# A change to a kernel

A Trainium2 kernel in raw Bass. Each change is traced through the code before it is run; then its result is given, and at the end why.

## The inputs

From the reference program:

~~~python
kernel_name = 'mk_vit_tower_d1_tok_img256_r4_248e32'
~~~

The reference program's inputs, by name, type and shape:

~~~text
x: float32 [32, 64, 64, 64]
L0_tok_ln_q_w: float32 [64]
L0_tok_ln_q_b: float32 [64]
L0_tok_Wq: float32 [64, 64]
L0_tok_ln_kv_w: float32 [64]
L0_tok_ln_kv_b: float32 [64]
L0_tok_Wkv: float32 [128, 64]
L0_tok_proj_w: float32 [64, 64]
L0_tok_proj_b: float32 [64]
L0_attn_Wx: float32 [64, 128]
L0_attn_bx: float32 [128]
L0_attn_Wbc: float32 [64, 256]
L0_attn_bbc: float32 [256]
L0_attn_Wd: float32 [64, 128]
L0_attn_bd: float32 [128]
L0_attn_Wy: float32 [128, 64]
L0_attn_by: float32 [64]
L0_ffn_w1s: float32 [255, 64]
L0_ffn_b1s: float32 [255]
L0_ffn_w2s: float32 [255, 64, 64]
L0_ffn_b2s: float32 [255, 64]
~~~

## The kernel

This version passes the check below. Parts that the changes do not touch are left out, as marked.

~~~python
import numpy as np
import concourse.bass as bass
from concourse import mybir
from contextlib import ExitStack
F32 = mybir.dt.float32
F32R = mybir.dt.float32r
ALU = mybir.AluOpType
ACT = mybir.ActivationFunctionType
AX = mybir.AxisListType
P = 128
B, C, HW = 32, 64, 64
S = 4
TH = HW // S
TOK = TH * TH
NP = S * S
HEADS = 8
HD = C // HEADS
PIX = HW * HW
# ... lines 19 to 25 stand in the diff
        return ctx.enter_context(nc.sbuf_tensor(name, shape, dt))
    def bank(name):
        return ctx.enter_context(nc.psum_tensor(name, [P, CH], F32))
# ... lines 29 to 74 stand in the diff
            ("w_zeroed", "w_loaded", "w_masks", "w_scaled", "w_prod", "w_folded"))
        with nc.Block() as block:
            @block.sync
# ... lines 78 to 88 stand in the diff
            def _(pool):
                g = nc.gpsimd
                n = [0]
                def step(ins):
                    ins.then_inc(masks, 1)
                    n[0] += 1
                    pool.wait_ge(masks, n[0])
                def band(view, fill_outside, lo_base, lo_pat, lo_mul, hi_base, hi_pat, hi_mul):
                    step(g.affine_select(out=view, in_=view, compare_op=ALU.is_ge, fill=fill_outside, base=lo_base,
                                         pattern=lo_pat, channel_multiplier=lo_mul))
                    step(g.affine_select(out=view, in_=view, compare_op=ALU.is_ge, fill=fill_outside, base=hi_base,
                                         pattern=hi_pat, channel_multiplier=hi_mul))
                step(g.memset(avg[:, :], 1.0 / C))
                for m in range(2):
                    v = avg[:, C * m:C * m + C]
                    band(v, 0.0, -C * m, [[0, C]], 1, C * m + C - 1, [[0, C]], -1)
# ... lines 105 to 107 left out
                step(g.tensor_tensor(cen[:, :], cen[:, :], avg[:, :], ALU.subtract))
# ... lines 109 to 112 left out
                    band(v, 0.0, 0, [[-HD, 16]], 1, HD - 1, [[HD, 16]], -1)
                step(g.memset(msel[:, :, :], 0.0))
                for e in range(2):
                    for b in range(2):
                        v = msel[:, e, 16 * e + 8 * b:16 * e + 8 * b + 8]
                        step(g.memset(v, 1.0 / C))
                        band(v, 0.0, -C * b, [[0, 8]], 1, C * b + C - 1, [[0, 8]], -1)
                step(g.memset(e_f[:, :, :], 1.0))
                band(e_f[:, :, :], 0.0, 0, [[16 * HD, NCH], [1, P]], -HD, HD - 1, [[-16 * HD, NCH], [-1, P]], HD)
                step(g.memset(eps[:, :], EPS))
# ... lines 123 to 146 stand in the diff
                pe.wait_ge(masks, CENTRED)
                for i in range(3):
# ... lines 149 to 564 stand in the diff
LEVELS = 8
NT = TILES * 4
ROW = 144
UNITS = 12
def scan_and_logits(nc, ctx, A, h1, pay, lg):
    def sb(name, shape, dt=F32):
        return ctx.enter_context(nc.sbuf_tensor(name, shape, dt))
    def sem(name):
        return ctx.enter_context(nc.semaphore(name))
    w_p = sb("w_p", [P, 2, 4, N_ST])
    w_y = sb("w_y", [P, C])
# ... lines 576 to 578 left out
    avg = sb("avg2", [P, P])
    ident = sb("ident", [P, P])
    eps = sb("eps2", [P, 1])
    xc2, sq2, r2, xc3, sq3, r3 = (sb(n, [P, TOK]) for n in ("xc2", "sq2", "r2", "xc3", "sq3", "r3"))
    xn2, xn3, h2 = (sb(n, [P, 2, TOK]) for n in ("xn2", "xn3", "h2"))
    delta, mag, pos, drive, states, y = (sb(n, [P, 2 * TOK]) for n in ("delta", "mag", "pos", "drive", "states", "y"))
    decay, om = (sb(n, [P, 2, 2 * TOK]) for n in ("decay", "om"))
    def bank(name):
        return ctx.enter_context(nc.psum_tensor(name, [P, CH], F32))
    b_x, b_bc, b_d, b_l2, b_l3, b_g0, b_g1, b_y = (bank("s_" + n) for n in ("x", "bc", "d", "l2", "l3", "g0", "g1", "y"))
    zeroed, loaded, masks = (sem("w2_" + n) for n in ("zeroed", "loaded", "masks"))
    block = ctx.enter_context(nc.Block())
    LOADS, ZEROED, MASKS = 16 * 9, 4, 7
    mean2, centred2, squared2, var2, ln2, rstd2, norm2 = (sem("s2_" + n) for n in "mean centred squared var ln rstd norm".split())
    proj_b, proj_x, proj_c, proj_d = (sem("s2_proj_" + n) for n in "bxcd")
    biased, magnitude, exp_mag, log_mag, softplus, decayed, one_minus, gated, driven, scanned, gated_y, y_out, h2_ready = (sem("s2_" + n) for n in
        "biased magnitude exp_mag log_mag softplus decayed one_minus gated driven scanned gated_y y_out h2_ready".split())
    mean3, centred3, squared3, var3, ln3, rstd3, norm3 = (sem("s3_" + n) for n in "mean centred squared var ln rstd norm".split())
    h_kept, x_rows, x_kept, logits01, logits23, kept01, kept23 = (sem("s3_" + n) for n in "h_kept x_rows x_kept logits01 logits23 kept01 kept23".split())
# ... lines 598 to 610 left out
    def _(sp):
        sp.wait_ge(zeroed, 1)
        for b in range(2):
            s = slice(C * b, C * b + C)
            sp.dma_start(w_p[s, b, :, :], A["scan_weights"].rearrange("c (k n) -> c k n", k=4)).then_inc(loaded, 16)
        sp.dma_start(w_y[:, :], A["L0_attn_Wy"]).then_inc(loaded, 16)
        sp.dma_start(b1[:, 0:NODES], A["b1r"].broadcast_to([P, NODES])).then_inc(loaded, 16)
# ... lines 618 to 620 left out
        done = [0]
        def step(ins):
            ins.then_inc(masks, 1)
            done[0] += 1
            pool.wait_ge(masks, done[0])
# ... lines 626 to 631 left out
        step(g.affine_select(out=ident[:, :], in_=ident[:, :], compare_op=ALU.not_equal, fill=1.0, base=0, pattern=[[-1, P]], channel_multiplier=1))
    @block.tensor
    def _(pe):
        mm = nc.tensor.matmul
# ... lines 636 to 639 left out
        def step(k, o):
# ... lines 641 to 648 left out
            if isinstance(i, int) and i == -1:
                pe.wait_ge(loaded, LOADS)
# ... lines 651 to 658 left out
            if there(i - 1):
# ... lines 660 to 664 left out
                mm(b_l3[:, 0:TOK], avg[:, :], h2[:, 1 - q, :], start=True, stop=True).then_inc(mean3, 1)
            if there(i + 2):
                if due(i + 2):
                    pe.wait_ge(ln2, i + 2)
                mm(b_l2[:, 0:TOK], avg[:, :], h1[:, bass.ts(i + 2, TOK)], start=True, stop=True).then_inc(mean2, 1)
# ... lines 670 to 681 left out
            if there(i - 1):
                pe.wait_ge(squared3, i)
                pe.wait_ge(h_kept, i)
                mm(b_l3[:, 0:TOK], avg[:, :], sq3[:, :], start=True, stop=True).then_inc(var3, 1)
# ... lines 686 to 692 left out
            if there(i + 2):
                pe.wait_ge(squared2, i + 3)
                mm(b_l2[:, 0:TOK], avg[:, :], sq2[:, :], start=True, stop=True).then_inc(var2, 1)
# ... lines 696 to 701 left out
        pe.wait_ge(masks, MASKS)
        sweep(pe, step)
    @block.scalar
    def _(act):
        a = nc.scalar
        act.preload_act_table_set("natural_log_exp_and_others")
        act.dma_start(b_p[:, 0:4], A["scan_biases"]).then_inc(loaded, 16)
        for b in range(2):
            act.dma_start(b_p[C * b:C * b + C, 4:5], A["L0_attn_by"].rearrange("(c o) -> c o", o=1)).then_inc(loaded, 16)
        act.wait_ge(zeroed, 4)
        for b in range(2):
            act.dma_start(w1[C * b:C * b + C, b, 0:NODES], A["w1T"]).then_inc(loaded, 16)
        def step(k, o):
            i = 2 * k + o
            q = o % 2
            if there(i + 1):
                act.wait_ge(proj_d, i + 2)
                a.activation(delta[:, :], b_d[:, :], ACT.Identity, bias=b_p[:, 3:4]).then_inc(biased, 1)
# ... lines 720 to 722 left out
                a.activation(mag[:, :], mag[:, :], ACT.Exp, scale=-1.0).then_inc(exp_mag, 1)
# ... lines 724 to 817 left out
GRP = 32
# ... lines 819 to 824 left out
def paths_and_slots(nc, ctx, A, h1, pay, lg, bits, wt, gid, ident, rows_d):
    def sb(name, shape, dt=F32):
        return ctx.enter_context(nc.sbuf_tensor(name, shape, dt))
    def sem(name):
        return ctx.enter_context(nc.semaphore("t_" + name))
# ... lines 830 to 834 left out
    before = sb("before", [P, GRP, NT])
    first = sb("first", [P, GRP, NT])
# ... lines 837 to 842 left out
    slot, slot_i = sb("slot", [P, NT]), sb("slot_i", [P, NT], I32)
# ... lines 844 to 848 left out
    chosen, magnitudes, weight, steps, weights_done, consts, filled, zeroed, table = (sem(n) for n in
# ... lines 850 to 859 left out
        def step(ins):
            ins.then_inc(steps, 1)
            n[0] += 1
            v.wait_ge(steps, n[0])
# ... lines 864 to 926 left out
    def _(pe):
        mm = nc.tensor.matmul
# ... lines 929 to 946 left out
        def step(ins):
            ins.then_inc(consts, 1)
            n[0] += 1
            pool.wait_ge(consts, n[0])
# ... lines 951 to 955 left out
        step(g.affine_select(out=tri[:, :], in_=tri[:, :], compare_op=ALU.is_ge, fill=0.0, base=-1, pattern=[[1, P]], channel_multiplier=-1))
# ... lines 957 to 961 left out
        step(g.affine_select(out=ident[:, :], in_=ident[:, :], compare_op=ALU.not_equal, fill=1.0, base=0, pattern=[[-1, P]], channel_multiplier=1))
# ... lines 963 to 974 left out
    def _(sp):
# ... lines 976 to 983 left out
        for l in range(6):
            k, half = l // 2, l % 2
# ... lines 986 to 992 left out
        for half in range(2):
# ... lines 994 to 1011 left out
def mix_blocks(nc, ctx, lg, wt, gid, ident, rows_d, out_d):
    def sb(name, shape, dt=F32):
        return ctx.enter_context(nc.sbuf_tensor(name, shape, dt))
    def sem(name):
        return ctx.enter_context(nc.semaphore(name))
# ... lines 1017 to 1037 left out
    scaled, turned_a, turned_b, kept_a, kept_b, w_kept, mixed, mixed_kept, back, back_kept, ids_kept = (sem("m_" + n) for n in
# ... lines 1039 to 1056 left out
    def _(sp):
        def load(k, i):
            b = ROWS * k + i
            if due(b - ROWS + 1):
                sp.wait_ge(scaled, b - ROWS + 1)
                sp.wait_ge(turned_b, b - ROWS + 1)
                sp.wait_ge(ids_kept, b - ROWS + 1)
            src = rows_v[b, :, :] if isinstance(b, int) else rows_v[bass.ds(b, 1), :, :].rearrange("o p c -> (o p) c")
            sp.dma_start(rows[:, i, :], src).then_inc(rows_in[i], 16)
# ... lines 1066 to 1099 left out
        def step(k, j):
            m = TURN * k + j
            for h in range(2):
                if there(m):
                    b, i = 2 * m + h, 2 * j + h
                    g = act.value_load(gid[0:1, b:b + 1] if isinstance(b, int) else gid[0:1, bass.ds(b, 1)], min_val=0, max_val=GRP - 1)
                    if due(m - 1):
                        act.wait_ge(mixed, m - 1)
                    a.activation(w_cur[:, i % RING, :, :], wt[:, bass.ds(g, 1), :, :].rearrange("p o k c -> p (o k) c"), ACT.Copy).then_inc(w_kept, 1)
                    act.wait_ge(turned_a, b + 1)
                    a.activation(xsT[:, i % RING, 0:4, :], turned[h][0][:, :].rearrange("p (u n) -> p u n", u=4), ACT.Copy).then_inc(kept_a, 1)
            if there(m - 2):
                i = (2 * j - 4) % ROWS
                act.wait_ge(back, m - 1)
                q = k if j >= 2 else k - 1
                if due(q):
                    act.wait_ge(written[i], 16 * q)
                    act.wait_ge(written[i + 1], 16 * q)
                a.activation(orow[:, i:i + 2, :], rb[j % 2][:, 0:P].rearrange("p (b c) -> p b c", b=2), ACT.Copy).then_inc(back_kept, 1)
        steps_of(act, step, 2)
    @block.tensor
    def _(pe):
        mm = nc.tensor.matmul
# ... lines 1123 to 1174 left out
def program(nc, A, out):
    rows_d = nc.dram_tensor("rows_sorted", (NBLK * BLK, ROW), F32, kind="Internal").ap()
    with ExitStack() as top:
        h1 = top.enter_context(nc.sbuf_tensor("h1", [P, TILES * TOK], F32))
# ... lines 1179 to 1197 left out
def kernel(**inputs):
# ... lines 1199 to 1210 left out
    A = {n: nc.dram_tensor("in_" + n, a.shape, mybir.dt.from_np(a.dtype), kind="ExternalInput").ap() for n, a in arrays.items()}
# ... lines 1212 to 1215 left out
~~~

## The check

Each version is built for the chip and then run in the instruction-level simulator with its race detector on. The run must end, and the outputs must be finite and agree with the reference within bounds. A version can fail by a data race, a semaphore race, a deadlock, NaN or inf, wrong values, a read of memory that it has not written, or a refusal by the build. The simulator fills memory that was never written with NaN and refuses most reads of bytes that still belong to an earlier tile.

## Change 1, to the kernel above

~~~diff
--- before.py
+++ after.py
@@ -19,7 +19,7 @@
 TILES = B // 2
 CH = 512
 NCH = PIX // CH
-ORDER = [0, 2, 4, 6, 1, 3, 5, 7]
+ORDER = [0, 4, 2, 6, 1, 5, 3, 7]
 EPS = 1e-5
 def tokenizer(nc, ctx, A, h1):
     def sb(name, shape, dt=F32):
@@ -29,46 +29,46 @@
     def sem(name):
         return ctx.enter_context(nc.semaphore(name))
     x_v = A["x"].rearrange("(t b) c h w -> t (b c) (h w)", b=2)
-    x = sb("x_px", [P, 2, PIX])
-    x_hi = sb("x_hi", [P, 2, PIX], F32R)
-    x_lo = sb("x_lo", [P, 2, PIX], F32R)
-    x_sq = sb("x_sq", [P, NCH // 2, CH])
-    v_sb = sb("v_sb", [P, NCH, CH])
+    NX = 3
+    x = sb("x_px", [P, NX, PIX])
+    x_sq = sb("x_sq", [P, NCH, CH])
+    v_sb = sb("v_sb", [P, 2, NCH, CH])
     qk = sb("qk", [P, NCH, CH])
     va = sb("va", [P, NCH, CH])
+    half_px = sb("half_px", [P, TH, 2, HW])
+    quarter_px = sb("quarter_px", [P, TH, HW])
     pre1 = sb("pre1", [P, 1024])
     pre2 = sb("pre2", [P, TH, HW])
+    msq = sb("msq", [P, CH])
     rkv = sb("rkv", [P, CH])
-    sc = sb("sc", [P, CH])
-    ex = sb("ex", [P, CH])
-    a_hi = sb("a_hi", [P, CH], F32R)
-    a_lo = sb("a_lo", [P, CH], F32R)
+    a_sb = sb("a_sb", [P, CH])
     mx = sb("mx", [P, 2 * TH])
     sm = sb("sm", [P, 2 * TH])
     rc = sb("rc", [P, 2 * TH])
-    px_sum = sb("px_sum", [P, TOK])
-    q4 = sb("q4", [P, TH, HW])
+    q4 = sb("q4", [P, 2, TH, HW])
     rs2 = sb("rs2", [P, 2 * TOK])
     rq = sb("rq", [P, TOK])
     qs = sb("qs", [P, TOK])
     w_ld = sb("w_ld", [P, 4, P])
     w_sc = sb("w_sc", [P, 3, P])
-    w_hi = sb("w_hi", [P, 2, P], F32R)
-    w_lo = sb("w_lo", [P, 2, P], F32R)
+    w_kv = sb("w_kv", [P, 2, P])
+    w_out = sb("w_out", [P, P])
     gq = sb("gq", [P, P])
     vec = sb("vec", [P, 8])
     avg = sb("avg", [P, P])
+    avg_px = sb("avg_px", [P, P])
     cen = sb("cen", [P, P])
     sel = sb("sel", [P, 2, 32])
     msel = sb("msel", [P, 2, 32])
     e_f = va[:, 0:2, :].rearrange("p a (b m) -> p (a b) m", m=P)
-    e_r = sb("e_r", [P, NCH, P], F32R)
+    e_sw = sb("e_sw", [P, NCH, P])
     eps = sb("eps", [P, 1])
     b_k = [bank(f"b_k{i}") for i in range(2)]
-    b_w = [bank(f"b_w{i}") for i in range(2)]
-    b_s, b_m, b_q, b_b = bank("b_s"), bank("b_m"), bank("b_q"), bank("b_b")
-    x_in = [sem("x_in0"), sem("x_in1")]
-    LOADS, CENTRED, MASKS = 16 * 4, 8, 32
+    b_v = [bank(f"b_v{i}") for i in range(2)]
+    b_a = [bank(f"b_a{i}") for i in range(2)]
+    b_s, b_x = bank("b_s"), bank("b_x")
+    x_in = [sem(f"x_in{i}") for i in range(NX)]
+    LOADS, CENTRED, MASKS = 16 * 6, 8, 32
     with ExitStack() as wctx:
         wsem = lambda n: wctx.enter_context(nc.semaphore(n))
         zeroed, loaded, masks, scaled, prod, folded = (wsem(n) for n in
@@ -78,11 +78,15 @@
             def _(sp):
                 for b in range(2):
                     sp.dma_start(vec[C * b:C * b + C, 0:5], A["tok_vectors"]).then_inc(loaded, 16)
-                sp.wait_ge(zeroed, 1)
+                sp.dma_start(x[:, 0, :], x_v[0, :, :]).then_inc(x_in[0], 16)
+                sp.wait_ge(zeroed, 2)
                 for b in range(2):
                     s = slice(C * b, C * b + C)
-                    sp.dma_start(w_ld[s, :, s], A["tok_weights"].rearrange("c (k d) -> c k d", k=4)).then_inc(loaded, 16)
-                for t in range(2):
+                    o = slice(C * (1 - b), C * (1 - b) + C)
+                    w = A["tok_weights"].rearrange("c (k d) -> c k d", k=4)
+                    sp.dma_start(w_ld[s, :, s], w).then_inc(loaded, 16)
+                    sp.dma_start(w_out[o, s], w[:, 3, :]).then_inc(loaded, 16)
+                for t in range(1, NX):
                     sp.dma_start(x[:, t, :], x_v[t, :, :]).then_inc(x_in[t], 16)
                 sp.wait_ge(loaded, LOADS)
             @block.gpsimd
@@ -123,24 +127,24 @@
             @block.vector
             def _(v):
                 nc.vector.memset(w_ld[:, :, :], 0.0).then_inc(zeroed, 1)
+                nc.vector.memset(w_out[:, :], 0.0).then_inc(zeroed, 1)
                 v.wait_ge(loaded, LOADS)
                 v.wait_ge(masks, CENTRED)
                 for i, w in ((0, 0), (1, 2), (2, 2)):
                     nc.vector.tensor_scalar(w_sc[:, i, :], w_ld[:, i, :], vec[:, w:w + 1], None, ALU.mult).then_inc(scaled, 1)
+                nc.vector.tensor_scalar(avg_px[:, :], avg[:, :], 1.0 / NP, None, ALU.mult).then_inc(folded, 1)
                 v.wait_ge(prod, 1)
                 for i in range(2):
-                    nc.vector.tensor_copy(w_hi[:, i, :], b_k[0][:, P * (i + 1):P * (i + 2)]).then_inc(folded, 1)
-                nc.vector.tensor_scalar(gq[:, :], b_k[0][:, 0:P], C ** -0.5, None, ALU.mult).then_inc(folded, 1)
+                    nc.vector.tensor_copy(w_kv[:, i, :], b_k[0][:, P * (i + 1):P * (i + 2)]).then_inc(folded, 1)
+                nc.vector.tensor_scalar(gq[:, :], b_k[0][:, 0:P], C ** -0.5 / NP, None, ALU.mult).then_inc(folded, 1)
                 nc.vector.tensor_scalar(vec[:, 5:6], b_k[1][:, 0:1], C ** -0.5, None, ALU.mult).then_inc(folded, 1)
                 nc.vector.tensor_copy(vec[:, 6:7], b_k[1][:, 1:2]).then_inc(folded, 1)
-                v.wait_ge(folded, 5)
-                for i in range(2):
-                    nc.vector.tensor_tensor(w_lo[:, i, :], b_k[0][:, P * (i + 1):P * (i + 2)], w_hi[:, i, :].bitcast(F32),
-                                            ALU.subtract).then_inc(folded, 1)
                 v.wait_ge(prod, 2)
-                nc.vector.tensor_tensor(vec[:, 7:8], b_w[0][:, 0:1], vec[:, 4:5], ALU.add).then_inc(folded, 1)
+                nc.vector.tensor_tensor(vec[:, 7:8], b_v[0][:, 0:1], vec[:, 4:5], ALU.add).then_inc(folded, 1)
                 v.wait_ge(masks, MASKS)
-                nc.vector.tensor_copy(e_r[:, :, :], e_f[:, :, :]).then_inc(folded, 1)
+                for b in range(2):
+                    s, o = slice(C * b, C * b + C), slice(C * (1 - b), C * (1 - b) + C)
+                    nc.vector.tensor_copy(e_sw[:, :, s], e_f[:, :, o]).then_inc(folded, 1)
             @block.tensor
             def _(pe):
                 pe.wait_ge(scaled, 3)
@@ -149,416 +153,377 @@
                     nc.tensor.matmul(b_k[0][:, P * i:P * (i + 1)], cen[:, :], w_sc[:, i, :], start=True, stop=True)
                 nc.tensor.matmul(b_k[1][:, 0:1], w_ld[:, 0, :], vec[:, 1:2], start=True, stop=True)
                 nc.tensor.matmul(b_k[1][:, 1:2], w_ld[:, 2, :], vec[:, 3:4], start=True, stop=True).then_inc(prod, 1)
-                pe.wait_ge(folded, 7)
-                nc.tensor.matmul(b_w[0][:, 0:1], w_ld[:, 3, :], vec[:, 6:7], start=True, stop=True).then_inc(prod, 1)
+                pe.wait_ge(folded, 6)
+                nc.tensor.matmul(b_v[0][:, 0:1], w_ld[:, 3, :], vec[:, 6:7], start=True, stop=True).then_inc(prod, 1)
     names = (
-        "split_hi split_lo squared pooled pooled_copied pooled_squared pooled_biased q_moments q_mean_sq q_var q_ln "
-        "q_rstd q_product q_scaled q_ready moments square_sums kv_mean_sq kv_var kv_clamped kv_ln kv_rstd k_product "
-        "qk_ready scores scores_scaled scores_max scores_shifted exps exp_sum exp_recip exps_scaled weights weights_hi "
-        "weights_lo a_spread va_ready v_product v_copied halved quartered attn_out h1_ready")
+        "px_halved px_quartered pooled pooled_squared pooled_biased q_moments q_mean_sq q_var q_ln q_rstd q_product "
+        "q_scaled q_ready squared moments square_sums kv_mean_sq kv_var kv_clamped kv_ln kv_rstd kv_product v_copied "
+        "qk_ready scores scores_scaled scores_max scores_shifted exps exp_sum exp_recip exps_scaled weights "
+        "a_spread va_ready halved quartered attn_out h1_ready")
     done = {n: sem(n) for n in names.split()}
-    def tile(k, o):
-        return 2 * k + o, o % 2
     block = ctx.enter_context(nc.Block())
-    STEADY = (TILES - 2) // 2
+    def px(t, j, s=slice(0, P)):
+        return x[s, t % NX, CH * j:CH * j + CH]
+    LO, HI = slice(0, C), slice(C, P)
     @block.sync
     def _(sp):
-        def load(k, o):
-            t, par = tile(k, o)
-            sp.dma_start(x[:, par, :], x_v[t, :, :] if isinstance(t, int) else x_v[bass.ds(t, 1), :, :].rearrange("o p n -> (o p) n")).then_inc(x_in[par], 16)
-        def reload(k, o):
-            t, par = tile(k, o)
-            sp.wait_ge(done["split_lo"], 2 * t - 2)
-            sp.wait_ge(done["pooled"], 2 * t - 2)
-            sp.wait_ge(done["square_sums"], 2 * t - 2)
-            load(k, o)
-        with sp.Fori(1, STEADY + 1) as k:
-            reload(k, 0)
-            reload(k, 1)
+        for t in range(NX, TILES):
+            sp.wait_ge(done["kv_product"], NCH * (t - NX + 1))
+            sp.wait_ge(done["moments"], t - NX + 1)
+            sp.wait_ge(done["squared"], 4 * (t - NX + 1))
+            sp.wait_ge(done["px_halved"], 2 * (t - NX + 1))
+            sp.dma_start(x[:, t % NX, :], x_v[t, :, :]).then_inc(x_in[t % NX], 16)
     @block.scalar
     def _(act):
         a = nc.scalar
-        def split(k, o, half):
-            t, par = tile(k, o)
-            s = slice(half * PIX // 2, (half + 1) * PIX // 2)
-            a.activation(x_hi[:, par, s], x[:, par, s], ACT.Copy).then_inc(done["split_hi"], 1)
-        def square(k, o, half, part, first=False):
-            t, par = tile(k, o)
-            if part == 0 and not (first and half == 0):
-                act.wait_ge(done["square_sums"], 2 * t + half)
-            src = x[:, par, :].rearrange("p (j e n) -> p j e n", e=2, n=CH)[:, 2 * part:2 * part + 2, half, :]
-            a.activation(x_sq[:, 2 * part:2 * part + 2, :], src, ACT.Square).then_inc(done["squared"], 1)
-        def q_front(k, o):
-            t, par = tile(k, o)
-            act.wait_ge(done["pooled"], 2 * t + 2)
-            src = px_sum[:, :]
-            a.activation(rs2[:, 0:TOK], src, ACT.Copy, scale=1.0 / NP).then_inc(done["pooled_copied"], 1)
-            a.activation(rs2[:, TOK:2 * TOK], src, ACT.Square, scale=1.0 / NP).then_inc(done["pooled_squared"], 1)
-            a.activation(h1[:, bass.ts(t, TOK)], src, ACT.Identity, scale=1.0 / NP, bias=vec[:, 7:8]).then_inc(done["pooled_biased"], 1)
-        def q_moment(k, o):
-            t, par = tile(k, o)
+        def square(t, part):
+            if part == 0:
+                act.wait_ge(x_in[t % NX], 16 * (t // NX + 1))
+                if t > 0:
+                    act.wait_ge(done["square_sums"], t)
+            a.activation(x_sq[:, 2 * part:2 * part + 2, :], x[:, t % NX, 1024 * part:1024 * part + 1024].rearrange("p (j n) -> p j n", n=CH),
+                         ACT.Square).then_inc(done["squared"], 1)
+        def q_front(t):
+            act.wait_ge(done["pooled"], t + 1)
+            if t > 0:
+                act.wait_ge(done["q_moments"], t)
+            a.activation(rs2[:, TOK:2 * TOK], rs2[:, 0:TOK], ACT.Square, scale=NP ** -0.5).then_inc(done["pooled_squared"], 1)
+            a.activation(h1[:, TOK * t:TOK * t + TOK], rs2[:, 0:TOK], ACT.Identity, scale=1.0 / NP, bias=vec[:, 7:8]).then_inc(done["pooled_biased"], 1)
+        def q_moment(t):
             act.wait_ge(done["q_moments"], t + 1)
-            a.activation(rq[:, :], b_b[:, 0:TOK], ACT.Square).then_inc(done["q_mean_sq"], 1)
-        def q_back(k, o):
-            t, par = tile(k, o)
+            if t > 0:
+                act.wait_ge(done["q_scaled"], t)
+            a.activation(rq[:, :], b_x[:, 0:TOK], ACT.Square).then_inc(done["q_mean_sq"], 1)
+        def q_back(t):
             act.wait_ge(done["q_var"], t + 1)
             a.activation(rq[:, :], rq[:, :], ACT.Ln, bias=eps[:, :]).then_inc(done["q_ln"], 1)
             act.wait_ge(done["q_ln"], t + 1)
             a.activation(rq[:, :], rq[:, :], ACT.Exp, scale=-0.5).then_inc(done["q_rstd"], 1)
-        def q_final(k, o):
-            t, par = tile(k, o)
+        def q_final(t):
             act.wait_ge(done["q_scaled"], t + 1)
-            a.activation(q4[:, :, :].rearrange("p h (w s) -> p (h w) s", s=S),
+            if t > 1:
+                act.wait_ge(done["qk_ready"], NCH * (t - 1))
+            a.activation(q4[:, t % 2, :, :].rearrange("p h (w s) -> p (h w) s", s=S),
                          qs[:, :].rearrange("p (n s) -> p n s", s=1).broadcast_to([P, TOK, S]),
                          ACT.Identity, bias=vec[:, 5:6]).then_inc(done["q_ready"], 1)
-        def kv_mean(k, o):
-            t, par = tile(k, o)
+        def kv_mean(t):
             act.wait_ge(done["moments"], t + 1)
-            a.activation(rkv[:, :], b_m[:, :], ACT.Square).then_inc(done["kv_mean_sq"], 1)
-        def kv_rstd(k, o):
-            t, par = tile(k, o)
+            if t > 0:
+                act.wait_ge(done["kv_var"], t)
+            a.activation(msq[:, :], b_x[:, :], ACT.Square).then_inc(done["kv_mean_sq"], 1)
+        def kv_rstd(t):
             act.wait_ge(done["kv_var"], t + 1)
             a.activation(rkv[:, :], rkv[:, :], ACT.Relu).then_inc(done["kv_clamped"], 1)
             act.wait_ge(done["kv_clamped"], t + 1)
             a.activation(rkv[:, :], rkv[:, :], ACT.Ln, bias=eps[:, :]).then_inc(done["kv_ln"], 1)
             act.wait_ge(done["kv_ln"], t + 1)
             a.activation(rkv[:, :], rkv[:, :], ACT.Exp, scale=-0.5).then_inc(done["kv_rstd"], 1)
-        def copy_v(k, o, n):
-            t, par = tile(k, o)
-            act.wait_ge(done["v_product"], NCH * t + n + 1)
-            a.activation(v_sb[:, n, :], b_w[n % 2][:, :], ACT.Copy).then_inc(done["v_copied"], 1)
-        def softmax_exp(k, o):
-            t, par = tile(k, o)
+        def copy_v(t, n):
+            act.wait_ge(done["kv_product"], NCH * t + n + 1)
+            if t > 1:
+                act.wait_ge(done["va_ready"], NCH * (t - 2) + n + 1)
+            a.activation(v_sb[:, t % 2, n, :], b_v[n % 2][:, :], ACT.Copy).then_inc(done["v_copied"], 1)
+        def softmax_exp(t):
             act.wait_ge(done["scores_shifted"], 2 * t + 2)
-            a.activation(ex[:, :], sc[:, :], ACT.Exp).then_inc(done["exps"], 1)
-        def prepare(k, o, first=False):
-            t, par = tile(k, o)
-            act.wait_ge(x_in[par], 16 * (k + o // 2 + 1))
-            if not (first or isinstance(t, int) and t < 2):
-                act.wait_ge(done["v_product"], NCH * (t - 1))
-            split(k, o, 0)
-            split(k, o, 1)
-        def step(k, o, last=False):
-            if not last:
-                prepare(k, o + 1)
-            kv_mean(k, o)
-            if not last:
-                square(k, o + 1, 0, 0)
-                square(k, o + 1, 0, 1)
-            kv_rstd(k, o)
-            copy_v(k, o, 0)
-            copy_v(k, o, 1)
-            if not last:
-                q_front(k, o + 1)
-            copy_v(k, o, 2)
-            copy_v(k, o, 3)
-            if not last:
-                q_moment(k, o + 1)
-            softmax_exp(k, o)
-            copy_v(k, o, 4)
-            copy_v(k, o, 5)
-            if not last:
-                q_back(k, o + 1)
-            if not last:
-                square(k, o + 1, 1, 0)
-            copy_v(k, o, 6)
-            if not last:
-                q_final(k, o + 1)
-            copy_v(k, o, 7)
-            if not last:
-                square(k, o + 1, 1, 1)
+            a.activation(b_s[:, :], b_s[:, :], ACT.Exp).then_inc(done["exps"], 1)
+        def period(t):
+            copy_v(t, 0)
+            copy_v(t, 1)
+            if t > 0:
+                softmax_exp(t - 1)
+            kv_mean(t)
+            copy_v(t, 2)
+            copy_v(t, 3)
+            if t + 1 < TILES:
+                q_front(t + 1)
+            kv_rstd(t)
+            copy_v(t, 4)
+            copy_v(t, 5)
+            if t + 1 < TILES:
+                q_moment(t + 1)
+                square(t + 1, 0)
+                square(t + 1, 1)
+                q_back(t + 1)
+            copy_v(t, 6)
+            copy_v(t, 7)
+            if t + 1 < TILES:
+                q_final(t + 1)
+                square(t + 1, 2)
+                square(t + 1, 3)
         act.preload_act_table_set("natural_log_exp_and_others")
-        prepare(0, 0, first=True)
-        q_front(0, 0)
-        for part in range(2):
-            square(0, 0, 0, part, first=True)
-        q_moment(0, 0)
-        q_back(0, 0)
-        q_final(0, 0)
-        for part in range(2):
-            square(0, 0, 1, part)
-        step(0, 0)
-        with act.Fori(0, STEADY) as k:
-            step(k, 1)
-            step(k, 2)
-        step(STEADY, 1, last=True)
+        q_front(0)
+        q_moment(0)
+        q_back(0)
+        q_final(0)
+        for part in range(4):
+            square(0, part)
+        for t in range(TILES):
+            period(t)
+        softmax_exp(TILES - 1)
     @block.gpsimd
     def _(pool):
         g = nc.gpsimd
-        def split(k, o, half, first=False):
-            t, par = tile(k, o)
-            s = slice(half * PIX // 2, (half + 1) * PIX // 2)
-            if half == 0 and not first:
-                pool.wait_ge(done["v_product"], NCH * (t - 1))
-            pool.wait_ge(done["split_hi"], 2 * t + half + 1)
-            g.tensor_tensor(x_lo[:, par, s], x[:, par, s], x_hi[:, par, s].bitcast(F32), ALU.subtract).then_inc(done["split_lo"], 1)
-        def fold(k, o, half, first=False):
-            t, par = tile(k, o)
-            pool.wait_ge(done["va_ready"], NCH * t + 4 * half + 4)
-            v = va[:, 4 * half:4 * half + 4, :].rearrange("p j (h s w) -> p (j h) s w", s=S, w=HW)
+        def pool_px(t):
+            pool.wait_ge(x_in[t % NX], 16 * (t // NX + 1))
+            v = x[:, t % NX, :].rearrange("p (h s w) -> p h s w", s=S, w=HW)
+            H2 = TH // 2
+            for h in range(2):
+                s = slice(H2 * h, H2 * h + H2)
+                if t > 0:
+                    pool.wait_ge(done["px_quartered"], 2 * (t - 1) + h + 1)
+                g.tensor_tensor(half_px[:, s, :, :], v[:, s, 0:2, :], v[:, s, 2:4, :], ALU.add).then_inc(done["px_halved"], 1)
+            for h in range(2):
+                s = slice(H2 * h, H2 * h + H2)
+                pool.wait_ge(done["px_halved"], 2 * t + h + 1)
+                if t > 0:
+                    pool.wait_ge(done["pooled"], t)
+                g.tensor_tensor(quarter_px[:, s, :], half_px[:, s, 0, :], half_px[:, s, 1, :], ALU.add).then_inc(done["px_quartered"], 1)
+        def fold(t, e):
+            pool.wait_ge(done["va_ready"], NCH * t + 4 * e + 4)
+            v = va[:, 4 * e:4 * e + 4, :].rearrange("p j (h s w) -> p (j h) s w", s=S, w=HW)
             p1 = pre1[:, :].rearrange("p (g s w) -> p g s w", s=2, w=HW)
-            if not (first and half == 0):
-                pool.wait_ge(done["quartered"], 2 * t + half)
+            if t > 0 or e > 0:
+                pool.wait_ge(done["quartered"], 2 * t + e)
             g.tensor_tensor(p1, v[:, :, 0:2, :], v[:, :, 2:4, :], ALU.add).then_inc(done["halved"], 1)
-            pool.wait_ge(done["halved"], 2 * t + half + 1)
-            if half == 0 and not first:
+            pool.wait_ge(done["halved"], 2 * t + e + 1)
+            if e == 0 and t > 0:
                 pool.wait_ge(done["attn_out"], t)
-            dst = pre2[:, :, :].rearrange("p (j e h) w -> p j e h w", e=2, h=2)[:, :, half, :, :]
+            dst = pre2[:, :, :].rearrange("p (j e h) w -> p j e h w", e=2, h=2)[:, :, e, :, :]
             p1 = pre1[:, :].rearrange("p (j h s w) -> p j h s w", h=2, s=2, w=HW)
             g.tensor_tensor(dst, p1[:, :, :, 0, :], p1[:, :, :, 1, :], ALU.add).then_inc(done["quartered"], 1)
-        def step(k, o, first=False, last=False):
-            if not last:
-                split(k, o + 1, 0, first=first)
-            if not first:
-                fold(k, o - 1, 0, first=isinstance(k, int) and 2 * k + o == 1)
-                fold(k, o - 1, 1)
-            if not last:
-                split(k, o + 1, 1)
-        split(0, 0, 0, first=True)
-        split(0, 0, 1)
-        step(0, 0, first=True)
-        step(0, 1)
-        with pool.Fori(1, STEADY) as k:
-            step(k, 0)
-            step(k, 1)
-        step(STEADY, 0)
-        step(STEADY, 1, last=True)
-        fold(STEADY, 1, 0)
-        fold(STEADY, 1, 1)
+        pool_px(0)
+        for t in range(TILES):
+            if t + 1 < TILES:
+                pool_px(t + 1)
+            if t > 0:
+                fold(t - 1, 0)
+                fold(t - 1, 1)
+        fold(TILES - 1, 0)
+        fold(TILES - 1, 1)
     @block.vector
     def _(v):
         d = nc.vector
-        def pool_px(k, o, half):
-            t, par = tile(k, o)
-            if half == 0:
-                v.wait_ge(x_in[par], 16 * (k + o // 2 + 1))
-                if not (isinstance(t, int) and t == 0):
-                    v.wait_ge(done["pooled_biased"], t)
-            d.tensor_reduce(px_sum[:, half * TOK // 2:(half + 1) * TOK // 2].rearrange("p (h w) -> p h w", w=TH),
-                            x[:, par, half * PIX // 2:(half + 1) * PIX // 2].rearrange("p (h s w u) -> p h w s u", h=TH // 2, s=S, u=S),
-                            AX.XY, ALU.add).then_inc(done["pooled"], 1)
-        def qk_mul(k, o, n):
-            t, par = tile(k, o)
+        def slot(n):
+            return 4 * (n // 4) + ORDER[n] // 2
+        def pool_last(t):
+            v.wait_ge(done["px_quartered"], 2 * t + 2)
+            if t > 0:
+                v.wait_ge(done["pooled_biased"], t)
+                v.wait_ge(done["pooled_squared"], t)
+                v.wait_ge(done["q_product"], t)
+            d.tensor_reduce(rs2[:, 0:TOK], quarter_px[:, :, :].rearrange("p h (w u) -> p (h w) u", u=S), AX.X, ALU.add).then_inc(done["pooled"], 1)
+        def qk_mul(t, n):
             j = ORDER[n]
             if n == 0:
                 v.wait_ge(done["q_ready"], t + 1)
-            v.wait_ge(done["k_product"], NCH * t + n + 1)
-            if n % 4 == 0 and not (isinstance(t, int) and t == 0):
-                v.wait_ge(done["scores"], 2 * t + n // 4 - 1)
-            d.tensor_tensor(qk[:, n, :].rearrange("p (h s w) -> p h s w", s=S, w=HW),
+            v.wait_ge(done["kv_product"], NCH * t + n + 1)
+            if n % 4 == 0 and t > 0:
+                v.wait_ge(done["scores"], 2 * (t - 1) + n // 4 + 1)
+            d.tensor_tensor(qk[:, slot(n), :].rearrange("p (h s w) -> p h s w", s=S, w=HW),
                             b_k[n % 2][:, :].rearrange("p (h s w) -> p h s w", s=S, w=HW),
-                            q4[:, 2 * j:2 * j + 2, :].rearrange("p h (o w) -> p h o w", o=1).broadcast_to([P, 2, S, HW]),
+                            q4[:, t % 2, 2 * j:2 * j + 2, :].rearrange("p h (o w) -> p h o w", o=1).broadcast_to([P, 2, S, HW]),
                             ALU.mult).then_inc(done["qk_ready"], 1)
-        def va_mul(k, o, n):
-            t, par = tile(k, o)
-            v.wait_ge(done["a_spread"], NCH * t + n + 1)
+        def va_mul(t, n):
+            v.wait_ge(done["a_spread"], 4 * t + n // 2 + 1)
             if n == 0:
                 v.wait_ge(done["v_copied"], NCH * (t + 1))
-            if n % 4 == 0 and not (isinstance(t, int) and t == 0):
-                v.wait_ge(done["halved"], 2 * t - 1 + n // 4)
-            d.tensor_tensor(va[:, n, :], b_w[n % 2][:, :], v_sb[:, n, :], ALU.mult).then_inc(done["va_ready"], 1)
-        def kv_var(k, o):
-            t, par = tile(k, o)
+            if n % 4 == 0 and t > 0:
+                v.wait_ge(done["halved"], 2 * (t - 1) + n // 4 + 1)
+            d.tensor_tensor(va[:, slot(n), :], b_a[n % 2][:, :], v_sb[:, t % 2, n, :], ALU.mult).then_inc(done["va_ready"], 1)
+        def kv_var(t):
             v.wait_ge(done["kv_mean_sq"], t + 1)
-            v.wait_ge(done["square_sums"], 2 * t + 2)
-            d.tensor_tensor(rkv[:, :], b_q[:, :], rkv[:, :], ALU.subtract).then_inc(done["kv_var"], 1)
+            v.wait_ge(done["square_sums"], t + 1)
+            if t > 0:
+                v.wait_ge(done["exps_scaled"], t)
+            d.tensor_tensor(rkv[:, :], b_x[:, :], msq[:, :], ALU.subtract).then_inc(done["kv_var"], 1)
         hs = lambda a, h: a[:, 256 * h:256 * h + 256].rearrange("p (s w u) -> p s w u", s=S, u=S)
         hb = lambda a, h: a[:, TH * h:TH * h + TH].rearrange("p (a w u) -> p a w u", a=1, u=1).broadcast_to([P, S, TH, S])
-        def softmax_a(k, o):
-            t, par = tile(k, o)
+        def softmax_a(t):
             v.wait_ge(done["scores"], 2 * t + 2)
             v.wait_ge(done["kv_rstd"], t + 1)
-            d.tensor_tensor(sc[:, :], b_s[:, :], rkv[:, :], ALU.mult).then_inc(done["scores_scaled"], 1)
+            d.tensor_tensor(b_s[:, :], b_s[:, :], rkv[:, :], ALU.mult).then_inc(done["scores_scaled"], 1)
             v.wait_ge(done["scores_scaled"], t + 1)
             d.tensor_reduce(mx[:, :].rearrange("p (h w) -> p h w", w=TH),
-                            sc[:, :].rearrange("p (h s w u) -> p h w s u", h=2, s=S, u=S), AX.XY, ALU.max).then_inc(done["scores_max"], 1)
+                            b_s[:, :].rearrange("p (h s w u) -> p h w s u", h=2, s=S, u=S), AX.XY, ALU.max).then_inc(done["scores_max"], 1)
             v.wait_ge(done["scores_max"], t + 1)
             for h in range(2):
-                d.tensor_tensor(hs(sc, h), hs(sc, h), hb(mx, h), ALU.subtract).then_inc(done["scores_shifted"], 1)
-        def softmax_b(k, o, first=False, last=False):
-            t, par = tile(k, o)
+                d.tensor_tensor(hs(b_s, h), hs(b_s, h), hb(mx, h), ALU.subtract).then_inc(done["scores_shifted"], 1)
+        def softmax_b(t):
             v.wait_ge(done["exps"], t + 1)
             d.tensor_reduce(sm[:, :].rearrange("p (h w) -> p h w", w=TH),
-                            ex[:, :].rearrange("p (h s w u) -> p h w s u", h=2, s=S, u=S), AX.XY, ALU.add).then_inc(done["exp_sum"], 1)
+                            b_s[:, :].rearrange("p (h s w u) -> p h w s u", h=2, s=S, u=S), AX.XY, ALU.add).then_inc(done["exp_sum"], 1)
             v.wait_ge(done["exp_sum"], t + 1)
+            d.tensor_tensor(b_s[:, :], b_s[:, :], rkv[:, :], ALU.mult).then_inc(done["exps_scaled"], 1)
             d.reciprocal(rc[:, :], sm[:, :]).then_inc(done["exp_recip"], 1)
-            d.tensor_tensor(ex[:, :], ex[:, :], rkv[:, :], ALU.mult).then_inc(done["exps_scaled"], 1)
-            if not last:
-                q_scale(k, o + 1)
             v.wait_ge(done["exps_scaled"], t + 1)
             v.wait_ge(done["exp_recip"], t + 1)
+            if t > 0:
+                v.wait_ge(done["a_spread"], 4 * t)
             for h in range(2):
-                d.tensor_tensor(hs(ex, h), hs(ex, h), hb(rc, h), ALU.mult).then_inc(done["weights"], 1)
-            v.wait_ge(done["weights"], 2 * t + 2)
-            if not first:
-                v.wait_ge(done["a_spread"], NCH * t)
-            d.tensor_copy(a_hi[:, :], ex[:, :]).then_inc(done["weights_hi"], 1)
-            v.wait_ge(done["weights_hi"], t + 1)
-            d.tensor_tensor(a_lo[:, :], ex[:, :], a_hi[:, :].bitcast(F32), ALU.subtract).then_inc(done["weights_lo"], 1)
-        def q_var(k, o):
-            t, par = tile(k, o)
+                d.tensor_tensor(hs(a_sb, h), hs(b_s, h), hb(rc, h), ALU.mult).then_inc(done["weights"], 1)
+        def q_var(t):
             v.wait_ge(done["q_mean_sq"], t + 1)
-            d.scalar_tensor_tensor(rq[:, :], rq[:, :], -1.0, b_b[:, TOK:2 * TOK], ALU.mult, ALU.add).then_inc(done["q_var"], 1)
-        def q_scale(k, o):
-            t, par = tile(k, o)
+            d.scalar_tensor_tensor(rq[:, :], rq[:, :], -1.0, b_x[:, TOK:2 * TOK], ALU.mult, ALU.add).then_inc(done["q_var"], 1)
+        def q_scale(t):
             v.wait_ge(done["q_rstd"], t + 1)
             v.wait_ge(done["q_product"], t + 1)
-            d.tensor_tensor(qs[:, :], b_b[:, 0:TOK], rq[:, :], ALU.mult).then_inc(done["q_scaled"], 1)
-        def finish(k, o):
-            t, par = tile(k, o)
+            if t > 0:
+                v.wait_ge(done["q_ready"], t)
+            d.tensor_tensor(qs[:, :], b_x[:, 0:TOK], rq[:, :], ALU.mult).then_inc(done["q_scaled"], 1)
+        def finish(t):
             v.wait_ge(done["attn_out"], t + 1)
             v.wait_ge(done["pooled_biased"], t + 1)
-            dst = h1[:, bass.ts(t, TOK)]
-            d.tensor_tensor(dst, b_b[:, 0:TOK], dst, ALU.add).then_inc(done["h1_ready"], 1)
-        def step(k, o, first=False, last=False):
-            for n in range(NCH):
-                qk_mul(k, o, n)
-                if n == 1 and not last:
-                    pool_px(k, o + 1, 0)
-                if not first:
-                    va_mul(k, o - 1, n)
-                if n == 4:
-                    kv_var(k, o)
-                if n == 6 and not (isinstance(k, int) and 2 * k + o < 2):
-                    finish(k, o - 2)
-            if not last:
-                pool_px(k, o + 1, 1)
-            softmax_a(k, o)
-            if not last:
-                q_var(k, o + 1)
-            softmax_b(k, o, first=first, last=last)
-        pool_px(0, 0, 0)
-        pool_px(0, 0, 1)
-        q_var(0, 0)
-        q_scale(0, 0)
-        step(0, 0, first=True)
-        step(0, 1)
-        step(0, 2)
-        with v.Fori(1, STEADY) as k:
-            step(k, 1)
-            step(k, 2)
-        step(STEADY, 1, last=True)
+            dst = h1[:, TOK * t:TOK * t + TOK]
+            d.tensor_tensor(dst, b_x[:, 0:TOK], dst, ALU.add).then_inc(done["h1_ready"], 1)
+        def period(t):
+            nxt = t + 1 < TILES
+            if t > 0:
+                softmax_a(t - 1)
+            qk_mul(t, 0)
+            qk_mul(t, 1)
+            if t > 0:
+                softmax_b(t - 1)
+            qk_mul(t, 2)
+            qk_mul(t, 3)
+            if nxt:
+                pool_last(t + 1)
+            kv_var(t)
+            if t > 0:
+                va_mul(t - 1, 0)
+                va_mul(t - 1, 1)
+            qk_mul(t, 4)
+            qk_mul(t, 5)
+            if nxt:
+                q_var(t + 1)
+            if t > 0:
+                va_mul(t - 1, 2)
+                va_mul(t - 1, 3)
+            qk_mul(t, 6)
+            qk_mul(t, 7)
+            if nxt:
+                q_scale(t + 1)
+            if t > 1:
+                finish(t - 2)
+            if t > 0:
+                for n in range(4, NCH):
+                    va_mul(t - 1, n)
+        pool_last(0)
+        q_var(0)
+        q_scale(0)
+        for t in range(TILES):
+            period(t)
+        softmax_a(TILES - 1)
+        softmax_b(TILES - 1)
+        finish(TILES - 2)
         for n in range(NCH):
-            va_mul(STEADY, 1, n)
-            if n == 4:
-                finish(STEADY, 0)
-        finish(STEADY, 1)
+            va_mul(TILES - 1, n)
+        finish(TILES - 1)
     @block.tensor
     def _(pe):
         mm = nc.tensor.matmul
-        def px(buf, par, j):
-            return buf[:, par, CH * j:CH * j + CH]
-        def three(dst, w, par, j):
-            mm(dst, w_hi[:, w, :], px(x_hi, par, j), start=True, stop=False)
-            mm(dst, w_lo[:, w, :], px(x_hi, par, j), start=False, stop=False)
-            return mm(dst, w_hi[:, w, :], px(x_lo, par, j), start=False, stop=True)
-        def k_mm(k, o, n):
-            t, par = tile(k, o)
+        def kv(t, n):
+            j, i = ORDER[n], n % 2
             if n == 0:
-                pe.wait_ge(done["split_lo"], 2 * t + 2)
-            if not (isinstance(t, int) and t == 0 and n < 2):
-                pe.wait_ge(done["qk_ready"], NCH * t + n - 1)
-            three(b_k[n % 2][:, :], 0, par, ORDER[n]).then_inc(done["k_product"], 1)
-        def v_mm(k, o, n, first=False):
-            t, par = tile(k, o)
-            if n < 2:
-                if not first:
-                    pe.wait_ge(done["va_ready"], NCH * (t - 1) + 7 + n)
-            else:
-                pe.wait_ge(done["v_copied"], NCH * t + n - 1)
-            three(b_w[n % 2][:, :], 1, par, ORDER[n]).then_inc(done["v_product"], 1)
-        def spread(k, o, n):
-            t, par = tile(k, o)
-            if n == 0:
-                pe.wait_ge(done["weights_lo"], t + 1)
-            if n < 2:
-                pe.wait_ge(done["v_copied"], NCH * t + 7 + n)
-            else:
-                pe.wait_ge(done["va_ready"], NCH * t + n - 1)
-            mm(b_w[n % 2][:, :], e_r[:, ORDER[n], :], a_hi[:, :], start=True, stop=False)
-            mm(b_w[n % 2][:, :], e_r[:, ORDER[n], :], a_lo[:, :], start=False, stop=True).then_inc(done["a_spread"], 1)
-        def scores(k, o, e):
-            t, par = tile(k, o)
+                pe.wait_ge(x_in[t % NX], 16 * (t // NX + 1))
+            m = NCH * t + n
+            if m > 1:
+                pe.wait_ge(done["qk_ready"], m - 1)
+                pe.wait_ge(done["v_copied"], m - 1)
+            mm(b_k[i][LO, :], w_kv[LO, 0, LO], px(t, j, LO), start=True, stop=True)
+            mm(b_v[i][HI, :], w_kv[LO, 1, LO], px(t, j, LO), start=True, stop=True)
+            mm(b_v[i][LO, :], w_kv[HI, 1, HI], px(t, j, HI), start=True, stop=True)
+            mm(b_k[i][HI, :], w_kv[HI, 0, HI], px(t, j, HI), start=True, stop=True).then_inc(done["kv_product"], 1)
+        def spread(t, i):
+            if i == 0:
+                pe.wait_ge(done["weights"], 2 * t + 2)
+            m = NCH * t + 2 * i
+            if m > 0:
+                pe.wait_ge(done["va_ready"], m)
+            lo, hi = ORDER[2 * i], ORDER[2 * i + 1]
+            mm(b_a[0][LO, :], e_sw[LO, lo, LO], a_sb[LO, :], start=True, stop=True)
+            mm(b_a[0][HI, :], e_sw[LO, lo, HI], a_sb[LO, :], start=True, stop=True)
+            mm(b_a[1][LO, :], e_sw[HI, hi, LO], a_sb[HI, :], start=True, stop=True)
+            mm(b_a[1][HI, :], e_sw[HI, hi, HI], a_sb[HI, :], start=True, stop=True).then_inc(done["a_spread"], 1)
+        def scores(t, e):
             pe.wait_ge(done["qk_ready"], NCH * t + 4 * e + 4)
-            if e == 0 and not (isinstance(t, int) and t == 0):
-                pe.wait_ge(done["scores_scaled"], t)
+            if e == 0 and t > 0:
+                pe.wait_ge(done["weights"], 2 * t)
             for c in range(4):
                 i = mm(b_s[32 * c:32 * c + 32, :], sel[:, e, :], qk[:, 4 * e + c, :], start=e == 0, stop=e == 1)
             i.then_inc(done["scores"], 1)
-        def sums(k, o, e):
-            t, par = tile(k, o)
-            pe.wait_ge(done["squared"], 4 * t + 2 * e + 2)
-            if e == 0 and not (isinstance(t, int) and t == 0):
+        def mean(t):
+            pe.wait_ge(done["q_scaled"], t + 1)
+            if t > 2:
+                pe.wait_ge(done["h1_ready"], t - 2)
+            for e in range(2):
+                for c in range(4):
+                    i = mm(b_x[32 * c:32 * c + 32, :], msel[:, e, :], px(t, 2 * c + e), start=e == 0, stop=e == 1)
+            i.then_inc(done["moments"], 1)
+        def square_sum(t):
+            pe.wait_ge(done["squared"], 4 * t + 4)
+            pe.wait_ge(done["kv_mean_sq"], t + 1)
+            for e in range(2):
+                for c in range(4):
+                    i = mm(b_x[32 * c:32 * c + 32, :], msel[:, e, :], x_sq[:, 2 * c + e, :], start=e == 0, stop=e == 1)
+            i.then_inc(done["square_sums"], 1)
+        def q_moments(t):
+            pe.wait_ge(done["pooled_squared"], t + 1)
+            pe.wait_ge(done["pooled"], t + 1)
+            if t > 0:
                 pe.wait_ge(done["kv_var"], t)
-            for c in range(4):
-                i = mm(b_m[32 * c:32 * c + 32, :], msel[:, e, :], px(x, par, 2 * c + e), start=e == 0, stop=e == 1)
-            if e == 1:
-                i.then_inc(done["moments"], 1)
-            for c in range(4):
-                i = mm(b_q[32 * c:32 * c + 32, :], msel[:, e, :], x_sq[:, c, :], start=e == 0, stop=e == 1)
-            i.then_inc(done["square_sums"], 1)
-        def q_moments(k, o):
-            t, par = tile(k, o)
-            pe.wait_ge(done["pooled_squared"], t + 1)
-            pe.wait_ge(done["pooled_copied"], t + 1)
-            if not (isinstance(t, int) and t < 3):
-                pe.wait_ge(done["h1_ready"], t - 2)
-            if not (isinstance(t, int) and t == 0):
-                pe.wait_ge(done["q_scaled"], t)
-            mm(b_b[:, :], avg[:, :], rs2[:, :], start=True, stop=True).then_inc(done["q_moments"], 1)
-        def q_mm(k, o):
-            t, par = tile(k, o)
+            mm(b_x[:, :], avg_px[:, :], rs2[:, :], start=True, stop=True).then_inc(done["q_moments"], 1)
+        def q_mm(t):
             pe.wait_ge(done["q_var"], t + 1)
-            mm(b_b[:, 0:TOK], gq[:, :], rs2[:, 0:TOK], start=True, stop=True).then_inc(done["q_product"], 1)
-        def out_mm(k, o, scaled):
-            t, par = tile(k, o)
+            mm(b_x[:, 0:TOK], gq[:, :], rs2[:, 0:TOK], start=True, stop=True).then_inc(done["q_product"], 1)
+        def out_mm(t, scaled):
             pe.wait_ge(done["quartered"], 2 * t + 2)
             pe.wait_ge(done["q_scaled"], scaled)
-            if not (isinstance(t, int) and t == 0):
+            if t == TILES - 2:
+                pe.wait_ge(done["kv_var"], TILES)
+            if t == TILES - 1:
                 pe.wait_ge(done["h1_ready"], t)
             p2 = pre2[:, :, :].rearrange("p h (w u) -> p (h w) u", u=S)
             for u in range(S):
-                i = mm(b_b[:, 0:TOK], w_ld[:, 3, :], p2[:, :, u], start=u == 0, stop=u == S - 1)
+                i = mm(b_x[:, 0:TOK], w_out[:, :], p2[:, :, u], start=u == 0, stop=u == S - 1)
             i.then_inc(done["attn_out"], 1)
-        def step(k, o, first=False, last=False):
-            for n in range(NCH):
-                if n == 5:
-                    scores(k, o, 0)
-                k_mm(k, o, n)
-                if n == 1:
-                    sums(k, o, 1)
-                if not first:
-                    spread(k, o - 1, n)
-            if not last:
-                sums(k, o + 1, 0)
-            v_mm(k, o, 0, first=first)
-            v_mm(k, o, 1, first=first)
-            scores(k, o, 1)
-            v_mm(k, o, 2)
-            v_mm(k, o, 3)
-            if not last:
-                q_moments(k, o + 1)
-            v_mm(k, o, 4)
-            v_mm(k, o, 5)
-            if not last:
-                q_mm(k, o + 1)
-            v_mm(k, o, 6)
-            v_mm(k, o, 7)
-            if not first:
-                out_mm(k, o - 1, 2 * k + o + (1 if last else 2))
-        q_moments(0, 0)
-        sums(0, 0, 0)
-        q_mm(0, 0)
-        step(0, 0, first=True)
-        step(0, 1)
-        step(0, 2)
-        with pe.Fori(1, STEADY) as k:
-            step(k, 1)
-            step(k, 2)
-        step(STEADY, 1, last=True)
-        for n in range(NCH):
-            spread(STEADY, 1, n)
-        out_mm(STEADY, 1, TILES)
+        def period(t):
+            nxt = t + 1 < TILES
+            if t > 0:
+                scores(t - 1, 1)
+            kv(t, 0)
+            kv(t, 1)
+            mean(t)
+            kv(t, 2)
+            kv(t, 3)
+            square_sum(t)
+            if t > 0:
+                spread(t - 1, 0)
+            kv(t, 4)
+            kv(t, 5)
+            if nxt:
+                q_moments(t + 1)
+            if t > 0:
+                spread(t - 1, 1)
+            scores(t, 0)
+            kv(t, 6)
+            kv(t, 7)
+            if t > 0:
+                spread(t - 1, 2)
+            if nxt:
+                q_mm(t + 1)
+            if t > 1:
+                out_mm(t - 2, min(t + 2, TILES))
+            if t > 0:
+                spread(t - 1, 3)
+        q_moments(0)
+        q_mm(0)
+        for t in range(TILES):
+            period(t)
+        scores(TILES - 1, 1)
+        out_mm(TILES - 2, TILES)
+        for i in range(4):
+            spread(TILES - 1, i)
+        out_mm(TILES - 1, TILES)
 U32 = mybir.dt.uint32
 N_ST = 128
 NODES = 255
~~~

### Trace

1. Hunks in order.
   - ORDER becomes `[0, 4, 2, 6, 1, 5, 3, 7]`.
   - Buffers: x gets 3 slots, the hi/lo splits go, x_sq, v_sb and q4 grow, and half_px, quarter_px, msq, a_sb, w_kv, w_out, avg_px and e_sw are new. Banks are b_k×2, b_v×2, b_a×2, b_s and b_x. LOADS is 16*6.
   - Setup sync: x tile 0 goes early, w_out loads, and zeroed is awaited at 2.
   - Setup vector and PE: avg_px, w_kv, gq/NP, swapped e_sw, and folded awaited at 6.
   - Main block: every engine's loop is unrolled over 16 tiles; pooling moves to GpSimd; softmax works in place in b_s; b_x serves moments, q and output.

2. Space. Tokenizer KiB per partition now: x 48, x_sq 16, v_sb 32, qk 16, va 16, half_px 8, quarter_px 4, pre 8, msq/rkv/a_sb 6, q4 8, rs2/rq/qs 4, small weights about 7.5, e_sw 4, or about 177.5. Before: x, x_hi and x_lo took 96, and the total was about 190.5. It shrinks. PSUM is 2+2+2+1+1 = 8 banks of 2 KiB, the whole memory.

3. Setup counts. DMAs on `loaded`: vec 2, w_ld 2, w_out 2, giving 96 = LOADS. Sync waits `zeroed` 2, so both memsets precede the weight loads. `folded`: avg_px 1, w_kv 2 and 3, gq 4, vec5 5, vec6 6. The PE's `wait_ge(folded, 6)` therefore covers vec[:,6], and later increments need prod 2. avg is finished before the `cen` subtraction that the CENTRED wait covers.

4. Does the swap of halves stay consistent? kv writes `b_v[i][HI]` from px LO, so v_sb HI is batch 0. e_f is 1 where p = 16j + m//8. `e_sw[:, :, s]` from `e_f[:, :, o]` makes output LO carry batch 1, matching v_sb LO. `w_out[o, s]` sends HI rows to LO columns, which restores the order. vec[:,7] still uses the unswapped `w_ld[:, 3, :]`. The untouched diagonal of w_out is zero from the memset.

5. Does K=64 in spread drop weights? For i=0..3, lo = 0,2,1,3 and hi = 4,6,5,7. Rows 16j..16j+15 lie under 64 for j<4 and above otherwise, so every needed row is present. slot(n) for n=0..7 is 0,2,1,3,4,6,5,7, so slot 4e+c holds j=2c+e, as scores, fold and the moments assume.

6. Scaling. rs2 holds sums of 16; avg_px = avg/16 gives the mean. The square with scale 1/4 gives sum²/16, then /16 again, hence mean of (sum/16)². gq carries /NP, and h1 uses 1/NP. All agree.

7. x reuse. Reload of t=3 waits kv_product 8, moments 1, squared 4 and px_halved 2, the four readers of tile 0. The last, t=15, waits 104, 13, 52 and 26, which is tile 12. Each x_in semaphore has one DMA in flight, with thresholds 16*(t//3+1). The Trainium skill's DMA page makes the full increment the proof of landing.

8. b_x order on the PE: q_moments(0), q_mm(0); then per period mean(t), square_sum(t), q_moments(t+1), q_mm(t+1), out_mm(t-2).
   - mean waits q_scaled t+1 and, for t>2, h1_ready t-2, which is finish(t-3).
   - square_sum waits kv_mean_sq t+1; q_moments waits kv_var t; q_mm waits q_var, itself behind q_mean_sq.
   - A middle trip, t=7: out_mm(5) waits q_scaled 9, which is q_scale(8).

9. The tail of b_x. In period 15 out_mm(13) has no kv_var wait and no q_mm before it. Can it overwrite what kv_var(15) reads? spread(14,2) precedes it on the PE and waits va_ready 116, set by va_mul(14,3); DVE issues kv_var(15) before the va_muls, and the skill's PSUM page gives VectorE as strict FIFO. So kv_var has read. out_mm(14) does not wait h1_ready 14 for finish(13); it waits quartered 30, which needs va_ready 120 from va_mul(14,7), issued after finish(13). out_mm(15) has `wait_ge(done["h1_ready"], t)`.

10. b_s. scores(t,0) waits weights 2t, the last readers of tile t-1. scores(t,1) opens period t+1, before softmax_a(t) can pass `scores` 2t+2. DVE scale, max and shift are chained; ACT exp waits scores_shifted 2t+2; DVE's sum waits exps; the product waits exp_sum. Each DVE instruction has one PSUM tensor input and writes fp32, which is legal.

11. Other banks. kv at m waits qk_ready and v_copied m-1, so chunk m-2 is gone. spread at m=8t+2i waits va_ready m, freeing both b_a banks. va_mul waits a_spread 4t+n//2+1. a_sb is rewritten after a_spread 4t.

12. kv puts two row tiles into one bank: `b_v[i][HI, :]` from LO rows, then `b_v[i][LO, :]` from HI rows. Is that a collision? The outputs are quadrants 2-3 and 0-1, disjoint. The PSUM page measures the error for row tiles in one bank × quadrant, while AWS's guide warns about the same bank at all. This stays a residual risk. start=True clears only the quadrants written, and nothing accumulates over the other half.

13. SBUF rewrites.
   - rs2 low half waits pooled_biased, pooled_squared and q_product; the high half waits q_moments.
   - q4 slot waits qk_ready 8(t-1), tile t-2; v_sb waits va_ready 8(t-2)+n+1; x_sq waits square_sums t.
   - rkv waits exps_scaled t; msq waits kv_var t; rq waits q_scaled t; qs waits q_ready t.
   - half_px waits px_quartered and quarter_px waits pooled; GpSimd operands share partitions, so no core reads another's.
   - pre1 waits quartered; pre2 waits attn_out t; va waits halved.

14. Deadlock, first trip. Pool fills quarter_px, pool_last(0), q_front(0), q_moments(0), q_moment, q_var, then q_back and q_mm, q_scale, q_final. kv(0,0) needs only x_in, and qk_mul(0,0) has q_ready 1.

15. Middle period t. scores(t-1,1) feeds softmax_a; ACT copies v 0,1, then exp; qk 0,1 release kv 2,3; softmax_b gives weights for spread 0. pool_last(t+1) feeds q_front(t+1) before kv_rstd; kv_var(t) needs only mean and square_sum, already passed by the PE. copy_v 4,5 precede q_moment, and kv 6,7 need them. out_mm(t-2) needs fold(t-2), fed by period t-1 and by out_mm(t-3). No wait points forward in a circle.

16. Last trip. softmax_a(15) gets scores 32 ahead of out_mm(14); finish(14) precedes va_mul(15,0) on DVE, and out_mm(14) precedes spread(15,0) on the PE. The orders agree.

17. Weighing: no fault was found. The riskiest new access is the shared b_x in the tail; spread(14,2)'s `pe.wait_ge(done["va_ready"], m)` and out_mm(14)'s quartered wait close it. The row-tile sharing of b_v and b_k is the remaining doubt. The version is expected to pass.

Verdict before the run: it passes the check (chance of passing: 80 in 100).

### Result

The version passed the check. It also gave the right result on a Trainium2 chip.

## Why change 1 passed

A near version failed with a data race:

~~~text
PsumBankConflict: PSUM bank conflict (core 0): PE WRITE(b_x) and the earlier DVE READ(b_x) both use PSUM bank 7, partitions 0-31, and nothing orders them: the earlier instruction is DVE instruction #29 and engine PE is only synchronized with DVE instructions through #28.
Prior Instruction I-1494 : DVE TensorTensor wait:S[q_ready]>=1 out=[dt.float32@qs_set:[[256, 128], [1, 256]]] in=[dt.float32@b_x_set:[[512, 128], [1, 256]], dt.float32@rq_set:[[256, 128], [1, 256]]] op=AluOpType.mult  update:S[q_scaled]++1
[cut]
~~~

From that version to this one:

~~~diff
--- before.py
+++ after.py
@@ -453,8 +453,7 @@
             i.then_inc(done["scores"], 1)
         def mean(t):
-            if t > 1:
-                pe.wait_ge(done["h1_ready"], t - 1)
-            if t == 0:
-                pe.wait_ge(done["q_scaled"], 1)
+            pe.wait_ge(done["q_scaled"], t + 1)
+            if t > 2:
+                pe.wait_ge(done["h1_ready"], t - 2)
             for e in range(2):
                 for c in range(4):
~~~

The change puts three uses on one bank, `b_x`: the q moments and product, the two kv moment sums, and the attention output. The easiest break is at `mean(t)`, whose first matmul overwrites `b_x` while `q_scale(t)` may still be reading the q product there. `pe.wait_ge(done["q_scaled"], t + 1)` closes that for every tile.

The near version waited for `q_scaled` only at t == 0 and for `h1_ready` only at t > 1, so `mean(1)` had neither wait. The message's reader waits `q_ready>=1` and updates `q_scaled`, which is `q_scale(1)`. The PE writer is not named; likely it is `mean(1)`. Before it, `scores(0, 1)` waits `qk_ready` 8, set by `qk_mul(0, 7)`. DVE issues `q_scale(1)` directly after that, which fits "only synchronized with DVE instructions through #28" and a read at #29.

The second line, `h1_ready` t - 2 for t > 2, covers `finish(t-3)`, the reader of the `out_mm(t-3)` that PE issued in period t-1. By the code, the near version's t - 1 asked at t = 2 for `finish(0)`, whose `out_mm(0)` stands after `mean(2)` on the same queue: a deadlock, not run.

The rule is the PSUM page's: two engines on one bank × quadrant must be ordered.

The trace in hindsight. The forecast was right. Step 8 decided it: it sets down both waits in `mean`, though it neither runs `mean(1)` nor names the `q_scale` read that the first wait protects. Step 17 puts the greatest risk in the tail instead of there.

Step 15 is false in "kv_var(t) needs only mean and square_sum": for t > 0 it also waits `exps_scaled` t. `softmax_b(t-1)` sets that earlier on the same engine, so no circle follows.

The chip's right result answers step 12's doubt about two row tiles writing different quadrants of one bank, for this kernel as run; it does not make the pattern safe in general. Step 3's order of `avg` before `cen` rests partly on left-out mask lines.

To carry over. When separate PSUM banks are merged into one, list every write to the shared bank in the PE's order and check that it waits on the last reader of the previous contents. Run the first trips by hand, where conditions such as `t > 1` and `t == 0` can leave t = 1 with no wait.
